# A change to a kernel

A Trainium2 kernel in Tile for eight cores. Each change is traced through the code before it is run; then its result is given, and at the end why.

## The inputs

From the reference program:

~~~python
kernel_name = 'mk_decoder_postln_d1_seqx_r4_689a29'
~~~

The reference program's inputs, by name, type and shape, before any split over the cores:

~~~text
x: bfloat16 [8, 256, 512]
fside_S2_0: bfloat16 [256]
ctx_2048: bfloat16 [8, 256, 512]
L0_attn_q1_w: bfloat16 [512, 512]
L0_attn_k1_w: bfloat16 [512, 512]
L0_attn_q2_w: bfloat16 [512, 512]
L0_attn_k2_w: bfloat16 [512, 512]
L0_attn_v_w: bfloat16 [512, 512]
L0_attn_o_w: bfloat16 [512, 512]
L0_attn_lambda_param: bfloat16 [16]
L0_xattn_k: bfloat16 [32, 512]
L0_ffn_w1: bfloat16 [1365, 512]
L0_ffn_w3: bfloat16 [1365, 512]
L0_ffn_w2: bfloat16 [512, 1365]
~~~

## The kernel

This version passes the check below.

~~~python
import math
import concourse.bass as bass
import concourse.tile as tile
from concourse import mybir
from concourse.libnrt import PhysicalAddress, get_dma_mask_from_physical, logical_to_physical_core_id
BF = mybir.dt.bfloat16
F32 = mybir.dt.float32
U16 = mybir.dt.uint16
ACT = mybir.ActivationFunctionType
ALU = mybir.AluOpType
AX = mybir.AxisListType
P = 128
GROUPS = [list(range(8))]
HID = 1365
CH = 126
NCH = 11
HS = 6 * CH
HP = NCH * CH
REST = HID - HS - 4 * CH
FF = HS + 16
MAGIC = 192.0
def input_shard_spec():
    ax = ("core_a", "core_b", "hbm")
    return {
        "x": (ax, None, None),
        "ctx_2048": (ax, None, None),
        "L0_ffn_w1": (None, ("core_a", "core_b")),
        "L0_ffn_w3": (None, ("core_a", "core_b")),
        "L0_ffn_w2": (ax, None),
    }
def kernel(tc, ins, outs):
    nc = tc.nc
    out = outs[0]
    x_d, ctx_d = ins["x"], ins["ctx_2048"]
    skip_d, lam_d, kc_d = ins["fside_S2_0"], ins["L0_attn_lambda_param"], ins["L0_xattn_k"]
    w1_d, w3_d, w2_d = ins["L0_ffn_w1"], ins["L0_ffn_w3"], ins["L0_ffn_w2"]
    WN = ["q1", "k1", "q2", "k2", "v", "o"]
    w_d = {n: ins["L0_attn_%s_w" % n] for n in WN}
    scale = 1.0 / math.sqrt(32.0)
    def rev(ap):
        st = [list(q) for q in ap.ap]
        return bass.AP(ap.tensor, ap.offset + (st[-1][1] - 1) * st[-1][0], st[:-1] + [[-st[-1][0], st[-1][1]]])
    import contextlib
    with contextlib.ExitStack() as es:
        cp = es.enter_context(tc.sbuf_pool(name="const", bufs=1))
        wk = es.enter_context(tc.sbuf_pool(name="work", bufs=2))
        b8 = es.enter_context(tc.sbuf_pool(name="big8", bufs=3))
        psM = es.enter_context(tc.psum_pool(name="psM", bufs=8))
        dp = es.enter_context(tc.tile_pool(name="dram", bufs=1, space=bass.MemoryType.DRAM))
        wz = cp.tile([P, 512], BF, name="wz")
        nc.vector.memset(wz[:], 0.0)
        ident = cp.tile([P, P], BF, name="ident")
        nc.gpsimd.affine_select(out=ident[:], in_=wz[:, 0:P], compare_op=ALU.not_equal, fill=1.0, base=0,
                                pattern=[[-1, P]], channel_multiplier=1)
        warm = psM.tile([P, 512], F32, name="psm")
        for i in range(6):
            nc.tensor.matmul(warm[:], lhsT=wz[:, 0:P], rhs=wz[:], start=True, stop=True)
        x_sb = cp.tile([P, 2, 512], BF, name="x_sb")
        nc.sync.dma_start(out=x_sb[:], in_=x_d[0].rearrange("(t p) d -> p t d", p=P))
        wn = {}
        for g in range(3):
            t = b8.tile([P, 2, 4, 512], BF, name="wn%d" % g, tag="big8")
            for j in range(2):
                wn[WN[2 * g + j]] = t[:, j]
        for lo, hi in ((0, 1), (1, 4)):
            for n in WN[:5]:
                nc.sync.dma_start(out=wn[n][:, lo:hi],
                                  in_=w_d[n][lo * P:hi * P, :].rearrange("(c p) d -> p c d", p=P))
        pid = nc.sync.partition_id()
        w13s = []
        half = pid % 2
        for w, nm in ((w1_d, "w1s"), (w3_d, "w3s")):
            t = cp.tile([CH, 6, P], BF, name=nm)
            nc.gpsimd.memset(t[96:CH, 4, :], 0.0)
            nc.gpsimd.memset(t[:, 5, :], 0.0)
            nc.sync.dma_start(
                out=t[:, 0:4, :], in_=w[bass.ds(half * HS, 4 * CH), :].rearrange("(c p) d -> p c d", p=CH)
            )
            nc.sync.dma_start(out=t[0:REST, 4, :], in_=w[bass.ds(half * HS + 4 * CH, REST), :])
            nc.sync.dma_start(out=t[REST:CH, 4, :], in_=w[4 * CH + REST:5 * CH, :], cond=half < 1)
            nc.sync.dma_start(out=t[:, 5, :], in_=w[5 * CH:HS, :], cond=half < 1)
            w13s.append(t)
        w1s, w3s = w13s
        w2s = cp.tile([64, HP], BF, name="w2s")
        nc.vector.memset(w2s[:, HID:HP], 0.0)
        nc.sync.dma_start(out=w2s[:, 0:HID], in_=w2_d[:, :])
        nc.sync.dma_start(out=wn["o"], in_=w_d["o"].rearrange("(c p) d -> p c d", p=P))
        ctx_sb = cp.tile([P, 2, 512], BF, name="ctx_sb")
        nc.sync.dma_start(out=ctx_sb[:], in_=ctx_d[0].rearrange("(t p) d -> p t d", p=P))
        skip_sb = cp.tile([P, 2], BF, name="skip_sb")
        with nc.allow_non_contiguous_dma(reason="256 values"):
            nc.sync.dma_start(out=skip_sb[:], in_=skip_d.rearrange("(t p) -> p t", p=P))
        lam_sb = cp.tile([P, 16], BF, name="lam_sb")
        nc.sync.dma_start(out=lam_sb[:], in_=bass.AP(lam_d, 0, [[0, P], [1, 16]]))
        ksb = cp.tile([32, 512], BF, name="ksb")
        nc.sync.dma_start(out=ksb[:], in_=kc_d[:, :])
        krev = cp.tile([32, 640], BF, name="krev")
        nc.gpsimd.memset(krev[:, 512:640], 0.0)
        nc.gpsimd.tensor_copy(out=krev[:, 0:512], in_=rev(ksb[:]))
        kpad = dp.tile([32, 640], BF, name="kpad")
        nc.sync.dma_start(out=kpad[:], in_=krev[:])
        G = cp.tile([P, 32, 512], BF, name="G")
        x1rep = cp.tile([P, 16, 512], BF, name="x1rep")
        def load_g(g):
            kp = kpad[:]
            nc.sync.dma_start(
                out=G[:, 8 * g:8 * g + 8, :],
                in_=bass.AP(kp.tensor, kp.offset + 8 * g * 640, [[1, P], [640, 8], [1, 512]]),
            )
        def load_rest():
            load_g(0)
            load_g(1)
            for h2 in range(2):
                for j in range(8):
                    nc.sync.dma_start(
                        out=x1rep[64 * h2 + 8 * j:64 * h2 + 8 * j + 8, :, :],
                        in_=bass.AP(ctx_d, 8 * h2 * 512, [[512, 8], [16 * 512, 16], [1, 512]]),
                    )
            load_g(2)
            load_g(3)
        ones = cp.tile([P, P], BF, name="ones")
        nc.vector.memset(ones[:], 1.0)
        onesf = cp.tile([P, P], F32, name="onesf")
        nc.vector.memset(onesf[:], 1.0)
        Bs = cp.tile([P, 16], BF, name="Bs")
        nc.gpsimd.affine_select(out=Bs[:], in_=ones[:, 0:16], compare_op=ALU.is_ge, fill=0.0, base=0,
                                pattern=[[-8, 16]], channel_multiplier=1)
        nc.gpsimd.affine_select(out=Bs[:], in_=Bs[:], compare_op=ALU.is_ge, fill=0.0, base=7,
                                pattern=[[8, 16]], channel_multiplier=-1)
        Sel = cp.tile([P, 2, 32], BF, name="Sel")
        nc.vector.memset(Sel[:], 0.0)
        for pp in range(2):
            nc.vector.tensor_copy(out=Sel[:, pp, 16 * pp:16 * pp + 16], in_=Bs[:])
        BD = cp.tile([P, 16, 8], BF, name="BD")
        nc.vector.tensor_copy(out=BD[:], in_=Bs[:].unsqueeze(2).to_broadcast([P, 16, 8]))
        mhalf = cp.tile([P, 1], F32, name="mhalf")
        nc.vector.memset(mhalf[:], -0.5)
        mmag = cp.tile([P, 1], F32, name="mmag")
        nc.vector.memset(mmag[:], -MAGIC)
        pmag = cp.tile([P, 1], F32, name="pmag")
        nc.vector.memset(pmag[:], MAGIC)
        pick = cp.tile([P, 2, P], BF, name="pick")
        gate = cp.tile([P, 1], F32, name="gate")
        pk = cp.tile([P, 2], F32, name="pk")
        nc.vector.tensor_reduce(out=pk[:], in_=ident[:].rearrange("p (i z) -> p z i", z=32)[:, 0:2, :], axis=AX.X,
                                op=ALU.add)
        nc.vector.tensor_copy(out=pick[:], in_=pk[:].unsqueeze(2).to_broadcast([P, 2, P]))
        negm = []
        for i in range(4):
            t = cp.tile([P, P], BF, name="negm%d" % i)
            nc.vector.memset(t[:], 0.0)
            negm.append(t)
        def tr(o, i):
            k = i.shape[0]
            nc.tensor.transpose(o, i, ident[:k, :k])
        xT = cp.tile([P, 4, 256], BF, name="xT")
        ps = psM.tile([P, 4, 256], BF, name="psm")
        for t in range(2):
            for c in range(4):
                tr(ps[:, c, t * P:(t + 1) * P], x_sb[:, t, c * P:(c + 1) * P])
        nc.vector.tensor_copy(out=xT[:], in_=ps[:])
        qk = {n: cp.tile([P, 4, 256], BF, name="p_" + n) for n in WN[:4]}
        va = cp.tile([P, 2, 16, 33], BF, name="va")
        nc.vector.memset(va[:, :, :, 32:33], 1.0)
        def proj_transpose(names, ec):
            k = len(names)
            w = wk.tile([P, 2, 4, P], BF, name="wTc", bufs=4)
            if ec == 0:
                for j, n in enumerate(names):
                    ps = psM.tile([P, 4, P], BF, name="psm")
                    for dc in range(4):
                        tr(ps[:, dc, :], wn[n][:, ec, dc * P:(dc + 1) * P])
                    if j:
                        nc.vector.tensor_copy(out=w[:, j], in_=ps[:])
                    else:
                        nc.scalar.copy(out=w[:, j], in_=ps[:])
                return w
            ps = psM.tile([P, 2, 4, P], BF, name="psm")
            for j, n in enumerate(names):
                for dc in range(4):
                    tr(ps[:, j, dc, :], wn[n][:, ec, dc * P:(dc + 1) * P])
            if ec < 2 and names[0] != "q2":
                nc.scalar.copy(out=w[:, 0:k], in_=ps[:, 0:k])
            else:
                nc.vector.tensor_copy(out=w[:, 0:k], in_=ps[:, 0:k])
            return w
        def proj_apply(names, ec, w):
            if names == ("v",):
                pp = psM.tile([P, 256], F32, name="psm")
                for t in range(2):
                    for dc in range(4):
                        nc.tensor.matmul(pp[:, t * P:(t + 1) * P], lhsT=xT[:, dc, t * P:(t + 1) * P],
                                         rhs=w[:, 0, dc, :], start=(dc == 0), stop=(dc == 3))
                nc.scalar.copy(out=va[:, :, 4 * ec:4 * ec + 4, 0:32],
                               in_=pp[:].rearrange("p (t h e) -> p t h e", t=2, h=4))
            else:
                if ec:
                    both = psM.tile([P, 2, 256], F32, name="psm")
                    pps = [both[:, j] for j in range(2)]
                else:
                    pps = [psM.tile([P, 256], F32, name="psm")[:] for j in range(2)]
                for j in range(2):
                    for dc in range(4):
                        nc.tensor.matmul(pps[j], lhsT=w[:, j, dc, :], rhs=xT[:, dc, :], start=(dc == 0), stop=(dc == 3))
                for j, n in enumerate(names):
                    if j and ec == 0:
                        nc.vector.tensor_copy(out=qk[n][:, ec, :], in_=pps[j])
                    else:
                        nc.scalar.copy(out=qk[n][:, ec, :], in_=pps[j])
        NAMES = {"a": ("q1", "k1"), "b": ("q2", "k2"), "v": ("v",)}
        held = {}
        def projections(seq):
            for op in seq.split():
                kind, m, ec = op[0], op[1], int(op[2])
                if kind == "T":
                    held[m, ec] = proj_transpose(NAMES[m], ec)
                else:
                    proj_apply(NAMES[m], ec, held.pop((m, ec)))
                yield
        wTo = cp.tile([P, 4, 512], BF, name="wTo")
        def transpose_o():
            for dc in range(4):
                ps = psM.tile([P, 512], BF, name="psm")
                for ec in range(4):
                    tr(ps[:, ec * P:(ec + 1) * P], wn["o"][:, ec, dc * P:(dc + 1) * P])
                nc.scalar.copy(out=wTo[:, dc, :], in_=ps[:])
                yield
        sums = cp.tile([P, 4], F32, name="sums")
        sc = cp.tile([P, 4], F32, name="sc")
        s23 = cp.tile([P, 1], F32, name="s23")
        own = [cp.tile([P, FF], BF, name="own%d" % i) for i in range(2)]
        own2 = cp.tile([P, NCH * 64], BF, name="own2")
        nc.gpsimd.memset(sums[:], 0.0)
        nc.gpsimd.memset(own2[96:P, :], 0.0)
        for o in own:
            nc.gpsimd.memset(o[:, HS:FF], 0.0)
        fw = [cp.tile([P, 8, FF], BF, name="fw%d" % i) for i in range(2)]
        fw2 = cp.tile([P, 8, NCH * 64], BF, name="fw2")
        def ffn_weights():
            shards = ((w1s, CH, 6 * P), (w3s, CH, 6 * P), (w2s, 64, HP))
            def flat(i):
                return shards[i][0][:].rearrange("p c d -> p (c d)") if i < 2 else shards[i][0][:]
            def magnitudes(i):
                n, f = shards[min(i, 2)][1:]
                v = flat(min(i, 2))
                if i >= 2:
                    f = f // 2
                    v = v[:, (i - 2) * f:(i - 1) * f]
                junk = wk.tile([P, NCH * P], BF, name="junk", tag="gT")
                nc.scalar.activation(out=junk[:n, :f], in_=v, func=ACT.Abs, accum_out=sums[:n, i:i + 1])
            def transposed(i):
                t, n, m = ((w1s, 6, CH), (w3s, 6, CH), (w2s, NCH, 64))[i]
                ps = psM.tile([P, n, m], BF, name="psm")
                for c in range(n):
                    if i < 2:
                        tr(ps[:, c, :], t[:, c, :])
                    else:
                        tr(ps[0:CH, c, :], t[:, CH * c:CH * c + CH])
                return ps
            def collect(i, ps):
                n, o = ((P, own[0][:, 0:HS]), (P, own[1][:, 0:HS]), (CH, own2[0:CH, :]))[i]
                v = ps[0:n].rearrange("p a b -> p (a b)")
                if i < 2:
                    nc.vector.tensor_scalar(out=o, in0=v, scalar1=-MAGIC, scalar2=None, op0=ALU.add)
                else:
                    nc.scalar.activation(out=o, in_=v, func=ACT.Identity, bias=mmag[0:n, :])
            def ternary(i):
                n = shards[i][1]
                v = flat(i)
                eng = nc.gpsimd if i < 2 else nc.vector
                eng.tensor_scalar(out=v, in0=v, scalar1=rsc[:n, i:i + 1], scalar2=MAGIC, op0=ALU.mult, op1=ALU.add)
                if i < 2:
                    yield
                nc.vector.tensor_scalar(out=v, in0=v, scalar1=MAGIC - 1, scalar2=MAGIC + 1, op0=ALU.max, op1=ALU.min)
            s_own = cp.tile([1, 4], F32, name="s_own")
            s_all = cp.tile([1, 8, 4], F32, name="s_all")
            with tc.collective(replica_groups=GROUPS, shared_outs=[s_all[:]], sems=1, stream="s") as cc:
                for i in range(4):
                    magnitudes(i)
                    yield
                pss = psM.tile([P, 4], F32, name="psm")
                nc.tensor.matmul(pss[0:1, :], lhsT=onesf[:, 0:1], rhs=sums[:], start=True, stop=True)
                yield
                nc.vector.memset(s_own[:, 3:4], 0.0)
                nc.vector.tensor_copy(out=s_own[:, 0:2], in_=pss[0:1, 0:2])
                nc.vector.tensor_reduce(out=s_own[:, 2:3], in_=pss[0:1, 2:4], axis=AX.X, op=ALU.add)
                inc = cc.remote_dma_broadcast_einops(s_all[:], s_own[:], remote_sem=cc.sems[0], repeat="R p f -> S p R f")
                cc.wait_inc(cc.sems[0], inc, acquire=[s_all[:]])
                nc.gpsimd.memset(G[:, 0:32:8, 0:1], 0.0)
                nc.gpsimd.memset(x1rep[:, 0, 0:1], 0.0)
                load_rest()
            yield
            with tc.collective(replica_groups=GROUPS, shared_outs=[fw[0][:], fw[1][:], fw2[:]], sems=3, stream="w") as cc:
                s_red = cp.tile([1, 4], F32, name="s_red")
                nc.vector.tensor_reduce(out=s_red[:], in_=s_all[:].rearrange("p r f -> p f r"), axis=AX.X, op=ALU.add)
                yield
                psr = psM.tile([P, 4], F32, name="psm")
                nc.tensor.matmul(psr[:], lhsT=onesf[0:1, :], rhs=s_red[:], start=True, stop=True)
                yield
                nc.vector.tensor_scalar(out=sc[:], in0=psr[:], scalar1=1.0 / (HID * 512), scalar2=None, op0=ALU.mult)
                rsc = cp.tile([P, 4], F32, name="rsc")
                nc.vector.reciprocal(out=rsc[:, 0:3], in_=sc[:, 0:3])
                nc.vector.tensor_tensor(out=s23[:], in0=sc[:, 1:2], in1=sc[:, 2:3], op=ALU.mult)
                yield
                for i in range(2):
                    yield from ternary(i)
                    yield
                for i in range(2):
                    collect(i, transposed(i))
                    inc = cc.remote_dma_broadcast_einops(fw[i][:], own[i][:], remote_sem=cc.sems[i],
                                                         repeat="R p f -> S p R f")
                    cc.wait_inc(cc.sems[i], inc, acquire=[fw[i][:]])
                    yield
                yield from ternary(2)
                yield
                ps = transposed(2)
                yield
                collect(2, ps)
                inc = cc.remote_dma_broadcast_einops(fw2[:], own2[:], remote_sem=cc.sems[2], repeat="R p f -> S p R f")
                cc.wait_inc(cc.sems[2], inc, acquire=[fw2[:]])
            yield
        x2e = cp.tile([P, 2, 4, P, 8], BF, name="x2e")
        ctxs = cp.tile([P, 2, 512], BF, name="ctxs")
        cT = cp.tile([P, 2, 4, P], BF, name="cT")
        skf = cp.tile([P, 2], F32, name="skf")
        def ctx_layouts():
            ps = psM.tile([P, 2, 4, P], BF, name="psm")
            for t in range(2):
                for c in range(4):
                    tr(ps[:, t, c, :], ctx_sb[:, t, c * P:(c + 1) * P])
            nc.scalar.copy(out=cT[:], in_=ps[:])
            nc.vector.tensor_copy(out=skf[:], in_=skip_sb[:])
            for t in range(2):
                nc.vector.tensor_scalar(out=ctxs[:, t], in0=ctx_sb[:, t], scalar1=skf[:, t:t + 1], scalar2=None,
                                        op0=ALU.mult)
            for t in range(2):
                for c in range(4):
                    nc.gpsimd.tensor_copy(out=x2e[:, t, c], in_=cT[:, t, c].unsqueeze(2).to_broadcast([P, P, 8]))
                    yield
        class Norm:
            def __init__(self, *ys, act=False):
                self.ys, self.act = ys, act
                k = len(ys)
                self.st = wk.tile([P, k, 6], F32, name="st%d" % k)
                for i in range(k):
                    self.stats(i)
            def stats(self, i):
                nc.vector.bn_stats(out=self.st[:, i], in_=self.ys[i])
                if i < len(self.ys) - 1:
                    return
                self.mv = wk.tile([P, 2], F32, name="mv")
                nc.vector.bn_aggr(out=self.mv[:], in_=self.st[:].rearrange("p k s -> p (k s)"))
                ve = wk.tile([P, 1], F32, name="ve")
                nc.vector.tensor_scalar(out=ve[:], in0=self.mv[:, 1:2], scalar1=1e-5, scalar2=None, op0=ALU.add)
                self.rs = wk.tile([P, 1], F32, name="rs")
                nc.gpsimd.tensor_tensor(out=self.rs[:], in0=ve[:], in1=mhalf[:], op=ALU.pow)
                if self.act:
                    self.nb = wk.tile([P, 1], F32, name="nb")
                    nc.gpsimd.tensor_scalar(out=self.nb[:], in0=self.mv[:, 0:1], scalar1=self.rs[:], scalar2=-1.0,
                                            op0=ALU.mult, op1=ALU.mult)
            def on_dve(self, o, y):
                nc.vector.tensor_scalar(out=o, in0=y, scalar1=self.mv[:, 0:1], scalar2=self.rs[:], op0=ALU.subtract,
                                        op1=ALU.mult)
            def on_act(self, o, y):
                nc.scalar.activation(out=o, in_=y, func=ACT.Identity, scale=self.rs[:], bias=self.nb[:])
            def apply(self, o):
                self.on_act(o, self.ys[0])
        x1ns, x2ns, atts, zss, x2Ts, gTs, xvs, aTs, vTs, norms = ({} for _ in range(10))
        for t in range(2):
            atts[t] = wk.tile([P, 512], BF, name="att")
        class Pair:
            def __init__(self, k, ec, t, i0):
                self.k, self.ec, self.t, self.i0 = k, ec, t, i0
                self.tq = slice(t * P, (t + 1) * P)
            def scores(self, other):
                s1 = [psM.tile([P, 2, 256], F32, name="psm") for _ in range(2)]
                for a in range(2):
                    for i in range(2):
                        rg = slice(32 * (self.i0 + i), 32 * (self.i0 + i) + 32)
                        nc.tensor.matmul(s1[i][:, a, :], lhsT=qk["q%d" % (a + 1)][rg, self.ec, self.tq],
                                         rhs=qk["k%d" % (a + 1)][rg, self.ec, :], start=True, stop=True)
                        yield
                self.nm = negm[self.k % 4]
                for i in range(2):
                    if i and other:
                        other.combine()
                    c = 32 * (self.i0 + i)
                    nc.vector.tensor_reduce(out=self.nm[:, c:c + 2], in_=s1[i][:], axis=AX.X, op=ALU.max, negate=True)
            def maxes(self):
                pst = psM.tile([P, P], BF, name="psm")
                tr(pst[:], self.nm[:])
                self.nmT = wk.tile([P, P], BF, name="nmT", bufs=3)
                nc.scalar.copy(out=self.nmT[:], in_=pst[:])
            def probs(self):
                s2 = [psM.tile([P, 2, 2, P], F32, name="psm") for _ in range(2)]
                for a in range(2):
                    for kc in range(2):
                        for i in range(2):
                            rg = slice(32 * (self.i0 + i), 32 * (self.i0 + i) + 32)
                            nc.tensor.matmul(s2[i][:, a, kc, :],
                                             lhsT=qk["k%d" % (a + 1)][rg, self.ec, kc * P:(kc + 1) * P],
                                             rhs=qk["q%d" % (a + 1)][rg, self.ec, self.tq], start=True, stop=False)
                            if i:
                                yield
                        for i in range(2):
                            r = 32 * (self.i0 + i)
                            nc.tensor.matmul(s2[i][:, a, kc, :], lhsT=pick[r:r + 2, a, :],
                                             rhs=self.nmT[r:r + 2, :], start=False, stop=True)
                self.s2 = s2
            def exps(self, lo=0, hi=2):
                if lo == 0:
                    self.pT = wk.tile([P, 2, 2, 2, P], BF, name="pT", bufs=3)
                for i in range(lo, hi):
                    nc.scalar.activation(out=self.pT[:, i], in_=self.s2[i][:], func=ACT.Exp, scale=scale)
            def values(self, bank):
                av = bank[:, P:P + 132].rearrange("p (a i e) -> p a i e", a=2, i=2)
                h0 = 4 * self.ec + self.i0
                for i in range(2):
                    for a in range(2):
                        for kc in range(2):
                            nc.tensor.matmul(av[:, a, i, :], lhsT=self.pT[:, i, a, kc, :],
                                             rhs=va[:, kc, h0 + i, :], start=(kc == 0), stop=(kc == 1))
                rc = wk.tile([P, 2, 2], F32, name="rc")
                nc.vector.reciprocal(out=rc[:], in_=av[:, :, :, 32])
                self.av, self.rc, self.h0 = av, rc, h0
            def combine(self):
                av, rc, h0 = self.av, self.rc, self.h0
                tm = wk.tile([P, 2, 2, 32], F32, name="tm", bufs=3)
                nc.vector.tensor_tensor(out=tm[:], in0=av[:, :, :, 0:32],
                                        in1=rc[:].unsqueeze(3).to_broadcast([P, 2, 2, 32]), op=ALU.mult)
                nc.gpsimd.tensor_tensor(out=tm[:, 1], in0=tm[:, 1],
                                        in1=lam_sb[:, h0:h0 + 2].unsqueeze(2).to_broadcast([P, 2, 32]), op=ALU.mult)
                nc.gpsimd.tensor_tensor(out=atts[self.t][:, h0 * 32:h0 * 32 + 64].rearrange("p (i e) -> p i e", i=2),
                                        in0=tm[:, 0], in1=tm[:, 1], op=ALU.subtract)
        def out_transpose(t):
            pst = psM.tile([P, 4, P], BF, name="psm")
            for c in range(4):
                tr(pst[:, c, :], atts[t][:, c * P:(c + 1) * P])
            aTs[t] = wk.tile([P, 4, P], BF, name="aT")
            if t:
                nc.vector.tensor_copy(out=aTs[t][:], in_=pst[:])
            else:
                nc.scalar.copy(out=aTs[t][:], in_=pst[:])
        def out_project(t):
            po = psM.tile([P, 512], F32, name="psm")
            nc.tensor.matmul(po[:], lhsT=ident[:], rhs=x_sb[:, t], start=True, stop=False)
            for c in range(4):
                nc.tensor.matmul(po[:], lhsT=aTs[t][:, c, :], rhs=wTo[:, c, :], start=False, stop=(c == 3))
            norms[1, t] = lambda: Norm(po[:], act=True)
        def stats(i, t):
            norms[i, t] = norms[i, t]()
        def norm1(t):
            x1ns[t] = wk.tile([P, 512], BF, name="x1n")
            norms[1, t].apply(x1ns[t][:])
        def conv_transpose(t):
            x1n = x1ns[t]
            pst = psM.tile([P, 4, P], BF, name="psm")
            for c in range(4):
                tr(pst[:, c, :], x1n[:, c * P:(c + 1) * P])
            vTs[t] = wk.tile([P, 4, P], BF, name="vT", tag="aT")
            nc.scalar.copy(out=vTs[t][:], in_=pst[:])
        def conv_products(t):
            xvs[t] = wk.tile([P, 512], BF, name="xv")
            nc.vector.tensor_tensor(out=xvs[t][:], in0=x1ns[t][:], in1=ctxs[:, t], op=ALU.mult)
        def conv_outer(t, lo, hi):
            for c in range(lo, hi):
                kv = x2e[:, t, c].rearrange("p (h j) i -> p h j i", h=16)
                nc.vector.tensor_tensor(
                    out=kv, in0=kv,
                    in1=vTs[t][:, c].rearrange("p (h i) -> p h i", h=16).unsqueeze(2).to_broadcast([P, 16, 8, 8]),
                    op=ALU.mult)
        def conv_skip(t):
            pc = psM.tile([P, 512], F32, name="psm")
            nc.tensor.matmul(pc[:], lhsT=BD[:].rearrange("p a b -> p (a b)"), rhs=xvs[t][:], start=True, stop=True)
            zss[t] = wk.tile([P, 512], BF, name="zs")
            nc.vector.tensor_tensor(out=zss[t][:], in0=pc[:], in1=ctx_sb[:, t], op=ALU.mult)
            nc.gpsimd.tensor_tensor(out=zss[t][:], in0=zss[t][:], in1=x1ns[t][:], op=ALU.add)
        def conv_group(t, pps):
            ycs = [psM.tile([P, 512], F32, name="psm") for _ in pps]
            for mc in range(4):
                for yc, pp in zip(ycs, pps):
                    for h2 in range(2):
                        hl = 2 * pp + h2
                        nc.tensor.matmul(yc[64 * h2:64 * h2 + 64, 0:512 - mc * P],
                                         lhsT=x2e[:, t, mc, 8 * hl:8 * hl + 8, :].rearrange("p j i -> p (j i)"),
                                         rhs=G[:, 16 * t + hl, mc * P:512], start=(mc == 0), stop=(mc == 3))
                yield
            for yc, pp in zip(ycs, pps):
                conv_gate(t, pp, yc)
        def conv_gate(t, pp, yc):
            ys = wk.tile([P, 512], BF, name="ys", bufs=3)
            nc.scalar.copy(out=ys[:], in_=rev(yc[:]))
            xr = x1rep[:, 8 * t + pp]
            nc.vector.tensor_tensor(out=xr, in0=ys[:], in1=xr, op=ALU.mult)
        def conv_part(t, p2):
            for pp in (2 * p2, 2 * p2 + 1):
                for _ in conv_group(t, (pp,)):
                    pass
        def conv_sum(t):
            pz = psM.tile([P, 512], F32, name="psm")
            for pp in range(8):
                if pp == 4:
                    yield
                q = 32 * (pp % 4)
                pq = 2 * (pp % 4) + pp // 4
                nc.tensor.matmul(pz[q:q + 32, :], lhsT=Sel[:, pp // 4, :], rhs=x1rep[:, 8 * t + pq], start=(pp < 4),
                                 stop=False)
            nc.tensor.matmul(pz[:], lhsT=ident[:], rhs=zss[t][:], start=False, stop=True)
            norms[2, t] = lambda: Norm(pz[:], act=(t == 0))
        def norm2(t):
            x2ns[t] = wk.tile([P, 512], BF, name="x2n")
            (norms[2, t].on_dve if t else norms[2, t].on_act)(x2ns[t][:], norms[2, t].ys[0])
        def ffn_pre(t):
            x2n = x2ns[t]
            pst = psM.tile([P, 4, P], BF, name="psm")
            for c in range(4):
                tr(pst[:, c, :], x2n[:, c * P:(c + 1) * P])
            x2Ts[t] = wk.tile([P, 4, P], BF, name="x2T", tag="aT")
            if t:
                nc.vector.tensor_copy(out=x2Ts[t][:], in_=pst[:])
            else:
                nc.scalar.copy(out=x2Ts[t][:], in_=pst[:])
            gTs[t] = wk.tile([P, NCH, P], BF, name="gT", tag="gT")
        def ffn_part(t, j0):
            n = min(4, NCH - j0)
            hh = [psM.tile([P, 4, P], F32, name="psm") for _ in range(2)]
            for u in range(2):
                for j in range(n):
                    for c in range(4):
                        o = CH * ((j0 + j) % 6)
                        nc.tensor.matmul(hh[u][:, j, :], lhsT=fw[u][:, 2 * c + (j0 + j) // 6, o:o + P],
                                         rhs=x2Ts[t][:, c, :], start=(c == 0), stop=(c == 3))
            sg = wk.tile([P, 4, P], BF, name="sg")
            nc.scalar.activation(out=sg[:, 0:n], in_=hh[0][:, 0:n], func=ACT.Silu, scale=sc[:, 0:1])
            nc.vector.scalar_tensor_tensor(out=gTs[t][:, j0:j0 + n], in0=hh[1][:, 0:n], scalar=s23[:], in1=sg[:, 0:n],
                                           op0=ALU.mult, op1=ALU.mult)
        def ffn_sum(t):
            pfs = []
            lo = 0
            for n in ((512,), (384, 128))[t]:
                pf = psM.tile([P, n], F32, name="psm")
                nc.tensor.matmul(pf[:], lhsT=ident[:], rhs=x2ns[t][:, lo:lo + n], start=True, stop=False)
                for j in range(NCH):
                    nc.tensor.matmul(pf[:], lhsT=gTs[t][0:CH, j, :],
                                     rhs=fw2[0:CH, lo // 64:(lo + n) // 64, 64 * j:64 * j + 64],
                                     start=False, stop=(j == NCH - 1))
                pfs.append(pf[:])
                lo += n
            norms[3, t] = lambda: Norm(*pfs, act=True)
        def finish(t):
            fin = wk.tile([P, 512], BF, name="fin")
            norms[3, t].apply(fin[:])
            allo = b8.tile([P, 8, 512], BF, name="allo", tag="big8")
            with tc.collective(replica_groups=GROUPS, shared_outs=[allo[:]], sems=1, stream="o%d" % t) as cc:
                inc = cc.remote_dma_broadcast_einops(allo[:], fin[:], remote_sem=cc.sems[0], repeat="R p f -> S p R f")
                cc.wait_inc(cc.sems[0], inc, acquire=[allo[:]])
            nc.sync.dma_start(out=out[:, t * P:(t + 1) * P, :].rearrange("r p l -> p r l"), in_=allo[:])
        def exit_to_rank0(t):
            fin = wk.tile([P, 512], BF, name="fin")
            norm = norms[3, t]
            norm.on_dve(fin[:, 0:384], norm.ys[0])
            norm.on_act(fin[:, 384:512], norm.ys[1])
            nc.sync.dma_start(out=out[0, t * P:(t + 1) * P, :], in_=fin[:], cond=pid < 1)
            allo = b8.tile([P, 8, 512], BF, name="allo", tag="big8")
            with tc.collective(replica_groups=GROUPS, shared_outs=[allo[:]], sems=1, stream="o%d" % t) as cc:
                sem = cc.sems[0]
                for arm in tc.SwitchCoreId([mybir.EngineType.Pool]):
                    rank = arm.logical % 8
                    chip = arm.logical - rank
                    node = arm.node_id_4
                    to = logical_to_physical_core_id(chip, node)
                    pa = PhysicalAddress.from_phys(to, node_id=node)
                    if rank:
                        cc.remote_dma(allo[:, rank], fin[:], remote_sem=sem, pid=pa.pnc, routing_id=pa.rid,
                                      dma_engine_mask=get_dma_mask_from_physical(int(arm) % 128, to))
                    else:
                        cc.wait_entry_barrier(synchronizes=[allo[:]])
                        total = sum(get_dma_mask_from_physical(logical_to_physical_core_id(chip + r, node), to).bit_count()
                                    for r in range(1, 8))
                        cc.wait_inc(sem, total, acquire=[allo[:]])
            nc.sync.dma_start(out=out[1:8, t * P:(t + 1) * P, :].rearrange("r p l -> p r l"), in_=allo[:, 1:8],
                              cond=pid < 1)
        order = [(0, 0), (0, 1), (1, 0), (2, 0), (3, 0), (1, 1), (2, 1), (3, 1)]
        units = [Pair(k, *order[k // 2], 2 * ((k + k // 2) % 2)) for k in range(16)]
        stream = projections("Ta0 Tb0 Tv0 Pa0 Pb0 Pv0 Ta1 Tb1 Tv1 Pa1 Pb1 Pv1 Ta2 Tb2 Tv2 Pa2 Pb2 Pv2 Ta3 Tb3 Tv3 Pa3 Pb3 Pv3")
        W, C, O = ffn_weights(), ctx_layouts(), transpose_o()
        def warm(n):
            ps = psM.tile([P, 512], F32, name="psm")
            for _ in range(n):
                nc.tensor.matmul(ps[:], lhsT=wz[:, 0:P], rhs=wz[:], start=True, stop=True)
        def call(f, *a):
            f(*a)
            yield
        p = stream
        c_ = call
        steps = {
            1: [p] * 2, 2: [p] * 2 + [W], 3: [p] * 2 + [W], 4: [p, p, W, p, C], 5: [p, W, p, C, C],
            6: [p, p, p, W, W, C, C], 7: [p, p, p, C, C], 8: [p, p, W, C, O, W], 9: [C, O], 10: [O], 11: [O],
            14: [c_(out_transpose, 0)],
        }
        post = {
            8: [W], 9: [W], 10: [W, W], 11: [W], 14: [c_(out_project, 0), c_(stats, 1, 0)],
        }
        warmers = {9: 3, 10: 5, 11: 5, 12: 6, 13: 6, 14: 2, 15: 4}
        def attend(k, dummies=0):
            bank = psM.tile([P, 512], F32, name="psm")
            for _ in range(dummies):
                nc.tensor.matmul(bank[:, 260:512], lhsT=wz[:, 0:P], rhs=wz[:, 0:252], start=True, stop=True)
            units[k].values(bank)
        def drain(g):
            for _ in g:
                pass
        engines = {mybir.EngineType.PE, mybir.EngineType.Activation, mybir.EngineType.DVE, mybir.EngineType.Pool}
        with tc.manual_schedule(engines=engines):
            for _ in range(5):
                next(stream)
            n = len(units)
            for k in range(n):
                if 2 <= k:
                    units[k - 2].maxes()
                    if 3 <= k:
                        units[k - 3].exps(1, 2)
                if 4 <= k:
                    attend(k - 4, warmers.get(k, 0))
                    if k < 10 or k == 13:
                        units[k - 4].combine()
                for g in steps.get(k, []):
                    next(g, None)
                todo = []
                if 2 <= k:
                    todo.append(units[k - 2].probs())
                todo.append(units[k].scores(units[k - 4] if k >= 10 and k != 13 else None))
                while todo:
                    for g in list(todo):
                        if next(g, "end") == "end":
                            todo.remove(g)
                if 2 <= k:
                    units[k - 2].exps(0, 1)
                for g in post.get(k, []):
                    next(g, None)
            units[14].maxes()
            norm1(0)
            units[13].exps(1, 2)
            attend(12, 4)
            units[12].combine()
            drain(units[14].probs())
            units[15].maxes()
            conv_transpose(0)
            units[14].exps()
            conv_outer(0, 0, 1)
            drain(units[15].probs())
            units[15].exps()
            attend(13, 2)
            units[13].combine()
            conv_outer(0, 1, 3)
            warm(1)
            part = conv_group(0, range(4))
            next(part)
            attend(14)
            units[14].combine()
            attend(15)
            units[15].combine()
            conv_outer(0, 3, 4)
            conv_products(0)
            next(W)
            nc.scalar.activation(out=gate[:], in_=mhalf[:], func=ACT.Silu)
            for _ in range(2):
                next(part)
            out_transpose(1)
            next(part)
            drain(part)
            out_project(1)
            stats(1, 1)
            drain(conv_group(0, (4,)))
            next(W)
            drain(conv_group(0, (5,)))
            conv_skip(0)
            norm1(1)
            conv_part(0, 3)
            conv_transpose(1)
            drain(conv_sum(0))
            conv_outer(1, 0, 2)
            stats(2, 0)
            conv_outer(1, 2, 4)
            next(W)
            warm(1)
            norm2(0)
            part = conv_group(1, range(4))
            for _ in range(4):
                next(part)
            conv_products(1)
            ffn_pre(0)
            drain(part)
            conv_part(1, 2)
            for g in (W, C, O):
                drain(g)
            ffn_part(0, 0)
            conv_skip(1)
            conv_part(1, 3)
            ffn_part(0, 4)
            drain(conv_sum(1))
            stats(2, 1)
            norm2(1)
            ffn_part(0, 8)
            ffn_sum(0)
            ffn_pre(1)
            stats(3, 0)
            finish(0)
            warm(2)
            ffn_part(1, 0)
            ffn_part(1, 4)
            ffn_part(1, 8)
            ffn_sum(1)
            stats(3, 1)
        exit_to_rank0(1)
~~~

## The check

Each version is built for the chip and then run in the instruction-level simulator with its race detector on. The run must end, and the outputs must be finite and agree with the reference within bounds. A version can fail by a data race, a semaphore race, a deadlock, NaN or inf, wrong values, a read of memory that it has not written, or a refusal by the build. The simulator fills memory that was never written with NaN and refuses most reads of bytes that still belong to an earlier tile. Tile gives a tile its slot at its first write; tiles of one tag take their slots in the order in which the code first writes them, while other ready work may be reordered; a deadlock over slots is found when the kernel is built. The race detector takes semaphore waits and drains, with what follows from them, as order. Queue order serves between TensorE's matmuls and transposes, except in the row-tile case below; on another engine it does not order a compute instruction's write after an earlier compute instruction's read, whatever the distance. It also counts as data races, when nothing orders them, two engines on one PSUM bank and 32-partition quadrant, reads included; two matmuls from different row tiles of one tiling mode into one bank and quadrant; and two Pool instructions in which different Q7 cores both read or both write the same 16 partitions, the cores being counted from each operand's start partition. A wait on an engine's compute instruction covers its earlier compute instructions. Most reads of SBUF or PSUM bytes last written under another tensor's name are refused, padding included.

## Change 1, to the kernel above

~~~diff
--- before.py
+++ after.py
@@ -350,10 +350,9 @@
                     return
                 self.mv = wk.tile([P, 2], F32, name="mv")
                 nc.vector.bn_aggr(out=self.mv[:], in_=self.st[:].rearrange("p k s -> p (k s)"))
-                ve = wk.tile([P, 1], F32, name="ve")
-                nc.vector.tensor_scalar(out=ve[:], in0=self.mv[:, 1:2], scalar1=1e-5, scalar2=None, op0=ALU.add)
                 self.rs = wk.tile([P, 1], F32, name="rs")
-                nc.gpsimd.tensor_tensor(out=self.rs[:], in0=ve[:], in1=mhalf[:], op=ALU.pow)
+                nc.gpsimd.scalar_tensor_tensor(out=self.rs[:], in0=self.mv[:, 1:2], scalar=1e-5, in1=mhalf[:],
+                                               op0=ALU.add, op1=ALU.pow)
                 if self.act:
                     self.nb = wk.tile([P, 1], F32, name="nb")
                     nc.gpsimd.tensor_scalar(out=self.nb[:], in0=self.mv[:, 0:1], scalar1=self.rs[:], scalar2=-1.0,
~~~

### Trace

1. The diff has one hunk, in `Norm.stats`. It drops tag `ve` from pool `wk` (two slots of [P, 1] F32) and the DVE add that filled it. The Pool `tensor_tensor` with `op=ALU.pow` becomes a Pool `scalar_tensor_tensor` reading `self.mv[:, 1:2]` and `mhalf[:]`, with immediate 1e-5, `op0=ALU.add`, `op1=ALU.pow`, writing `self.rs`. No PSUM bank, explicit semaphore or loop index changes.

2. Are the bytes written before they are read? `nc.vector.bn_aggr(out=self.mv[:], ...)` writes both columns of `mv`, and column 1 is the variance. `nc.vector.memset(mhalf[:], -0.5)` fills all 128 rows of `mhalf` in setup. Both operands are read under the names that wrote them, so uninitialised or foreign bytes do not arise.

3. Is the new DVE-to-Pool edge ordered? Formerly Pool waited on the add into `ve`, and that add followed `bn_aggr`. Now Pool depends directly on `bn_aggr` through `mv`. Tile records this read after write and emits the wait; `manual_schedule` fixes instruction order, while dependencies still come from the tile accesses. The edge stands without `ve`.

4. Slot reuse follows. The constructions run in the order (1,0), (1,1), (2,0), (2,1), (3,0), (3,1). Tag `mv` has two slots, so (2,0) takes the slot of (1,0). The first user's readers are now the Pool fused operation and the Pool `nb` instruction, both issued at (1,0). The release depends on all accessors, so the later `bn_aggr` waits for Pool.
   For the middle trip (2,1), `act` is false: Pool reads `mv` once and `on_dve` reads column 0. For the last trip (3,1), the slot of (2,1) is wanted, and `norm2(1)` was issued well before `stats(3, 1)`. No wait points forward in issue order, so no slot cycle appears.

5. Neighbours on Pool: the fused operation writes `rs`, then `nb` reads `rs` as `scalar1=self.rs[:]`. Every operand starts at partition 0 and covers 128 rows, so core k touches 16k to 16k+15 in both. The Trainium skill's GPSIMD page warns about partitions that a different core wrote; here the core is the same, and Tile tracks the `rs` dependency besides. The old pair had the same partition mapping.

6. Arithmetic: `(mv1 + 1e-5) ** -0.5` has the former operand order, with `in0 op0 scalar` first and then `op1 in1`. For variance 1 it gives about 0.999995. Both forms use fp32, so values agree to rounding and the base stays positive. No NaN or wrong value follows.

7. Are operands legal by memory and shape? Output, `in0` and `in1` are [P, 1] F32 in SBUF. `mv[:, 1:2]` starts four bytes into the tile, a multiple of its element size. Pool touches no PSUM. Space shrinks by the `ve` slots. None of this is refused.

8. Is the instruction itself legal on Pool? The printed kernel's only other use is `nc.vector.scalar_tensor_tensor` in `ffn_part`, on DVE. Pool uses here are `tensor_tensor`, `tensor_scalar`, `tensor_copy`, `memset` and `affine_select`. The skill's VectorE page names `scalar_tensor_tensor` among the forms whose start partitions the compiler back end compares; that does not state Pool support. The Trainium skill does not say whether Pool accepts this form with `pow`, so the question remains open.
   The surrounding code leans against acceptance. A two-operator Pool form would already have saved a cross-engine hop, yet the add sat on DVE and the exponent was kept as a [P, 1] tensor, `mhalf`, for a plain `tensor_tensor`. That is weak evidence of an instruction limit.

9. Weighing: ordering, slots, initialisation, partitions and arithmetic close. The riskiest new data access is Pool's direct read of `mv[:, 1:2]`, closed by the tracked write in `bn_aggr`. What remains is engine legality of the fused two-operator, two-tensor instruction on Pool, which no printed line establishes. If it is not accepted, the build stops before any simulation, ahead of every other possible fault. The forecast is a build refusal, held with moderate confidence, with a pass as the alternative.

Verdict before the run: the build refuses it (chance of passing: 40 in 100).

### Result

The version was refused by the build.

~~~text
ValueError: I-1248: Engine Pool is invalid for TensorScalarPtr instruction. Must be DVE. A scalar_tensor_tensor runs only on the Vector engine (DVE), and the compiler refuses the program. Use nc.vector.scalar_tensor_tensor
~~~

## Trying a fix

Step 8 found it: the build refuses the new `nc.gpsimd.scalar_tensor_tensor` in `Norm.stats` (I-1248), naming engine Pool and the TensorScalarPtr instruction, which must be DVE. Both constants are uniform, so Pool's printed two-operator form, `tensor_scalar`, can keep the fusion and the absence of `ve`.

~~~diff
--- before.py
+++ after.py
@@ -352,6 +352,6 @@
                 nc.vector.bn_aggr(out=self.mv[:], in_=self.st[:].rearrange("p k s -> p (k s)"))
                 self.rs = wk.tile([P, 1], F32, name="rs")
-                nc.gpsimd.scalar_tensor_tensor(out=self.rs[:], in0=self.mv[:, 1:2], scalar=1e-5, in1=mhalf[:],
-                                               op0=ALU.add, op1=ALU.pow)
+                nc.gpsimd.tensor_scalar(out=self.rs[:], in0=self.mv[:, 1:2], scalar1=1e-5, scalar2=-0.5, op0=ALU.add,
+                                        op1=ALU.pow)
                 if self.act:
                     self.nb = wk.tile([P, 1], F32, name="nb")
~~~

Pool already runs `tensor_scalar` with two operators in `ternary` and for `nb`, so the engine refusal should go. The value is still `(mv1 + 1e-5) ** -0.5`, in the same order. Tile still tracks `mv` and `rs`, no tile is added, and `mhalf` remains for `gate`. The new risk is `pow` as a second operator with an immediate on Pool, which is printed nowhere. That risk is small beside the otherwise unchanged dependencies. Chance of passing: 86 in 100.

The patched version was refused by the build.

~~~text
AssertionError: tensor_scalar on nc.gpsimd: op0=add and op1=pow must each be one of bypass, add, subtract, mult, max, min, is_equal, is_gt, is_ge, is_le, is_lt, the Pool engine's TENSOR_SCALAR op set (neuron-cc: NCC_IXCG966 "Instruction engine check failed (Pool)"; a bit-vector op pair is a Vector-engine-only form there, NCC_IBIR766). not_equal and the bit-vector ops run on nc.vector.tensor_scalar; divide, pow, mod and abs_max on neither engine's tensor_scalar
~~~

### A second try, on top of the first

The first try cured the refusal of I-1248, but its patch fell short: it put `pow` into an instruction that cannot carry it. The message checks `op0=add` and `op1=pow` against Pool's TENSOR_SCALAR op set; `add` is in that set and `pow` is not. It adds that `pow` runs on neither engine's `tensor_scalar`, so moving the line to `nc.vector` would not help. The version before the change computed the power with a Pool `tensor_tensor` on `mhalf`, and that version passed. The repair has to keep `pow` in that form while Pool still reads `self.mv[:, 1:2]` directly and `ve` stays gone. Two Pool instructions do this: `tensor_scalar` adds 1e-5 into `self.rs`, then `tensor_tensor` raises `self.rs` to `mhalf` in place. Only the single-instruction fusion is given up, since both fused forms were refused.

~~~diff
--- before.py
+++ after.py
@@ -352,6 +352,6 @@
                 nc.vector.bn_aggr(out=self.mv[:], in_=self.st[:].rearrange("p k s -> p (k s)"))
                 self.rs = wk.tile([P, 1], F32, name="rs")
-                nc.gpsimd.tensor_scalar(out=self.rs[:], in0=self.mv[:, 1:2], scalar1=1e-5, scalar2=-0.5, op0=ALU.add,
-                                        op1=ALU.pow)
+                nc.gpsimd.tensor_scalar(out=self.rs[:], in0=self.mv[:, 1:2], scalar1=1e-5, scalar2=None, op0=ALU.add)
+                nc.gpsimd.tensor_tensor(out=self.rs[:], in0=self.rs[:], in1=mhalf[:], op=ALU.pow)
                 if self.act:
                     self.nb = wk.tile([P, 1], F32, name="nb")
~~~

The `add` is in the printed op set, and `tensor_tensor` with `pow` ran before the change. Both instructions start at partition 0, so each Q7 core keeps its own 16 partitions, and Tile orders the read of `rs` after its write. The in-place form matches `zss` and `tm`. The new risks are one more Pool instruction per `Norm` and the first write of `rs` waiting for its slot's old readers, all issued earlier. Chance of passing: 95 in 100.

The patched version passed the check.

The run confirms that Pool accepts `add` in `tensor_scalar` followed by `pow` in `tensor_tensor`; the patched version was not run on a chip. The patch cures the fault and gives up the one-instruction fusion, while `ve` and the DVE add stay gone. The last forecast counts among "new risks" that "the first write of `rs`" waits for old readers. That wait is not new: `rs` was already a two-slot tile written by Pool.

## Why change 1 failed

Which engine may run an instruction is a separate question from whether its operands are legal there. The first message gives that rule for `scalar_tensor_tensor`, and its one other use in the kernel, in `ffn_part`, goes through `nc.vector`. Slots, values and order play no part.

The first try met a second rule, also taken from its message: the operators that an instruction may carry are limited too. Pool offers `pow` in `tensor_tensor` but not in `tensor_scalar`.

Before the change both rules were kept: the add ran as a DVE `tensor_scalar`, and the power ran as a Pool `tensor_tensor` on the [P, 1] tile `mhalf`.

On a chip. The build refuses this version, so no program exists and nothing reaches a chip.

The trace in hindsight. The forecast of a build refusal was right. Step 8 decided it: it separated instruction legality from operand legality and noted that the only other printed use is on DVE. Its evidence was weak by its own account, and the message settles the doubt.

Step 8 is wrong that such a form "would already have saved a cross-engine hop": with the add on DVE the chain crosses from DVE to Pool once, after `ve`, and without it once, after `mv`. What goes is a DVE instruction. The place of the add was no sign of an instruction limit either, since the patched version runs the same add on Pool. Nor are two operators a limit in themselves: `nb` is a Pool `tensor_scalar` with `op0` and `op1`, and it stands in the passing kernel. The exponent tensor `mhalf` was nevertheless a fair clue, since the first try showed that a Pool `tensor_scalar` cannot carry `pow`, and the patched version keeps `mhalf` for that reason.

Step 7 closes with "None of this is refused", which holds only for memory, shape and alignment, as step 8 then makes clear. The order of the six `Norm` constructions in step 4 recounts correctly.

To carry over. When a change moves or fuses work into a different instruction, or moves it to another engine, check that this instruction exists on that engine and that it takes each operator there; operands that are legal on the engine do not show it, nor does the operator's use in another instruction. By the messages `scalar_tensor_tensor` is Vector-only, and `pow` is refused in `tensor_scalar` on Pool and on Vector alike, although a Pool `tensor_tensor` takes it.
